# A change to a kernel

A Trainium2 kernel in raw Bass. Each change is traced through the code before it is run; then its result is given, and at the end why.

## The inputs

The reference program's inputs, by name, type and shape:

~~~text
x: float32 [32, 64, 256]
ctx_512: float32 [32, 64, 64]
L0_attn_conv_w: float32 [256, 1, 4]
L0_attn_conv_b: float32 [256]
L0_attn_x_proj_w: float32 [160, 256]
L0_attn_dt_proj_w: float32 [256, 128]
L0_attn_dt_proj_b: float32 [256]
L0_attn_A_log: float32 [256, 16]
L0_attn_D_param: float32 [256]
L0_xattn_Wq: float32 [2048, 256]
L0_xattn_w_kc_q: float32 [16, 128, 192]
L0_xattn_w_kc_kv: float32 [16, 128, 64]
L0_xattn_W_qr: float32 [16, 192, 64]
L0_xattn_W_kr: float32 [16, 64, 64]
L0_xattn_Wo: float32 [256, 2048]
L0_ffn_gate_w: float32 [8, 256]
L0_ffn_w1: float32 [8, 256, 176]
L0_ffn_w2: float32 [8, 176, 256]
L0_ffn_w3: float32 [8, 256, 176]
L0_ffn_sw1: float32 [256, 176]
L0_ffn_sw2: float32 [176, 256]
L0_ffn_sw3: float32 [256, 176]
~~~

## The kernel

This version passes the check below. Parts that the changes do not touch are left out, as marked.

~~~python
import numpy as np
import concourse.bass as bass
import concourse.mybir as mybir
from contextlib import ExitStack
P = 128
D = 256
KD = D // P
T_ALL, SEQ = 2048, 64
GT = 512
NG = T_ALL // GT
TT = GT // P
NB = GT // SEQ
NBP = NB // 2
NS, RANK, TAPS = 16, 128, 4
H, DC, DQ, R = 16, 64, 192, 64
# ... lines 16 to 23 left out
LOG_FLOOR = 1e-38
# ... lines 25 to 34 stand in the diff
    first = sum(UNITS[:step])
    return range(first, first + UNITS[step]) if ahead else range(0)
LN_PARTS = (1, 1, 2)
# ... lines 38 to 51 stand in the diff
FOLD_Q = (3, 3, 3, 3, 2, 2)
# ... lines 53 to 62 left out
def w13_at(n):
    first = sum(k for at, k in W13_AT.items() if at < n)
    return range(first, first + W13_AT.get(n, 0))
# ... lines 66 to 72 stand in the diff
QUERY_AT = (9, 11, 12)
# ... lines 74 to 85 left out
    def at(self, name, n):
        return self[name], n + CREDIT_OF.get(name, 0)
class Steps:
    def __init__(self, eng, s, name, per):
        self.eng, self.s, self.name, self.per, self.k, self.base = eng, s, name, per, 0, 0
    def start(self, round_):
        assert self.k in (0, self.per), (self.k, self.per)
        self.base, self.k = round_ * self.per, 0
        return self
    def mark(self, instruction):
        self.k += 1
        instruction.then_inc(self.s[self.name], 1)
    def at(self, k):
        return self.s.at(self.name, self.base + k)
    def link(self, instruction):
        self.mark(instruction)
        self.eng.wait_ge(*self.at(self.k))
def build(nc, a, out):
# ... lines 104 to 106 left out
    with ctx:
        def sb(name, shape, dt=f32):
            return ctx.enter_context(nc.sbuf_tensor(name, shape, dt))
        def sem(name):
            return ctx.enter_context(nc.semaphore(name))
# ... lines 112 to 116 left out
        conv_w = sb("conv_w", [P, KD, TAPS])
        vecs = sb("vecs", [P, 3, KD])
        conv_b, dt_b, d_par = vecs[:, 0, :], vecs[:, 1, :], vecs[:, 2, :]
# ... lines 120 to 133 left out
        x_raws = [sb(f"x_raw{k}", [P, TT, D]) for k in range(2)]
        x1 = sb("x1", [P, TT, D])
        x2 = sb("x2", [P, TT, D])
        ln_stats = [sb(f"ln_stats{k}", [P, TT, 6]) for k in range(3)]
        ln_mv = [sb(f"ln_mv{k}", [P, TT, 2]) for k in range(3)]
        ln_s = [sb(f"ln_s{k}", [P, 3, TT]) for k in range(3)]
        conv_in = sb("conv_in", [P, KD, NB, SEQ + TAPS - 1])
        xc = [sb(f"xc{k}", [P, KD, GT]) for k in range(2)]
        dt_ = [sb(f"dt{k}", [P, KD, GT]) for k in range(2)]
# ... lines 143 to 147 left out
        bc_parts = [sb(f"bc_parts{k}", [96, GT], bf16) for k in range(2)]
        fa, fb = sb("fa", [P, KD, GT]), sb("fb", [P, KD, GT])
        xn1 = fa[:, :, :].rearrange("p k t -> p (k t)").rearrange("p (t d) -> p t d", t=TT)
        th_c = fb
        dt_raw = fb[:, 1, :]
# ... lines 153 to 159 stand in the diff
        bd = sb("bd", [P, NB, P])
        kb = sb("kb", [P, NB, P])
        region = sb("region", [P, REGION])
        at = [0]
# ... lines 164 to 189 left out
        xn3 = region[:, 0:TT * D].rearrange("p (t d) -> p t d", t=TT)
# ... lines 191 to 196 left out
        bank = [ctx.enter_context(nc.psum_tensor(f"bank{i}", [P, GT], f32)) for i in range(8)]
# ... lines 198 to 201 left out
        tail_ps = [bank[0], bank[1]]
        w13_ps = [bank[6], bank[7]]
        def front_ps(g):
            x1t, dt_and_bc, z = ((0, 1), (0, 1), (2, 0)) if g == 0 else ((2, 2), (2, 2), (2, 2))
            return [[bank[i] for i in part_] for part_ in (x1t, dt_and_bc, z)]
        def hu_ps(use):
            return bank[(3, 4, 5, 6, 2)[use]] if use < 5 else bank[3 + (use - 5) % 3]
# ... lines 209 to 217 stand in the diff
            ffn act_g pool_act pe_w2 pe_prep1 pe_prep2 pe_prep3 prep2_out prep3_out""".split()
# ... lines 219 to 229 left out
        def loads_of(g, n):
# ... lines 231 to 236 stand in the diff
            for name, c in CREDIT["sync"].items():
                sp.sem_inc(s[name], c)
            def load(name, dst, src):
                sp.dma_start(dst, src).then_inc(s[name], 16)
            def load_x(g):
                if g >= 2:
                    sp.wait_ge(*s.at("tail", (g - 1) * TAIL_N))
                load(f"ld_x_{g % 2}", x_raws[g % 2][:, :, :], a["x"][bass.ds(g * GT, GT), :].rearrange("(n p) d -> p n d", p=P))
            def load_ctx(g):
                sp.wait_ge(*s.at("kv", g * KV_N))
                src = a["ctx"][bass.ds(g * GT, GT), :].rearrange("(b l) d -> l b d", l=SEQ)
# ... lines 248 to 346 left out
        def _(pool):
# ... lines 348 to 360 left out
            def rstd(k, g):
                dve_sem, pool_sem = LN_SEM[k]
                for part_ in range(LN_PARTS[k]):
                    ts = slice(part_ * TT // LN_PARTS[k], (part_ + 1) * TT // LN_PARTS[k])
# ... lines 365 to 368 left out
            def rope_keys(g):
# ... lines 370 to 379 left out
                kv.link(nc.gpsimd.tensor_tensor(kr[:, :, :], kr[:, :, :], cos, ALU.mult))
                for rows, cols in ((slice(0, SEQ), slice(0, DC)), (slice(SEQ, P), slice(DC, P))):
# ... lines 382 to 393 stand in the diff
                pool.wait_ge(*s.at("softmax", n * SM_N + SM_N))
                pool.wait_ge(*s.at("pe_at", n))
                inv = sm_s[:, 2, :].unsqueeze(2).to_broadcast([P, NB, SEQ])
                nc.gpsimd.tensor_tensor(sh, ex, inv, ALU.mult).then_inc(s["pool_at"], 1)
            def ffn_tile(g, m):
                n = g * MT + m
                pool.wait_ge(*s.at("ffn", (n + 1) * FFN_N))
# ... lines 401 to 413 stand in the diff
                    unit(g + 1, n)
                for n in states(PRE_TOO, ahead):
                    unit(g + 1, n)
                for p in range(HP):
                    norm(g, p)
                    if further and "ln" in FRONT[p]:
                        rstd(0, g + 2)
                    for n in states(PAIR0 + p, ahead):
                        unit(g + 1, n)
                rstd(2, g)
                for n in states(LN_SLOT, ahead):
# ... lines 425 to 433 stand in the diff
                    if ahead and m == TAIL_C:
                        pool.wait_ge(*s.at("unit", (g + 2) * NS * UNIT_N))
                        add_y(g + 1, NS - 2)
# ... lines 437 to 440 left out
        def _(act):
            for name, c in CREDIT["scalar"].items():
                act.sem_inc(s[name], c)
            def evict(dst, src, name):
# ... lines 445 to 454 stand in the diff
            def front_dt_raw(g):
                act.wait_ge(*s.at("pe_proj", 2 * g + 1))
                evict(dt_raw, front_ps(g)[1][0][:, :], "act_dt_raw")
            def front_bc(g):
# ... lines 459 to 473 stand in the diff
                for k in range(KD):
                    dst = da[:, n % 2, k, :].rearrange("p (b t) -> p b t", b=NB)[:, :, 1:]
                    src = dt_[g % 2][:, k, :].rearrange("p (b t) -> p b t", b=NB)[:, :, 1:]
                    nc.scalar.activation(dst, src, ACT.Exp, scale=a_neg[:, k, n:n + 1]).then_inc(s["act_da"], 1)
# ... lines 478 to 515 left out
            def ffn_tile(g, m):
# ... lines 517 to 519 left out
                nc.scalar.activation(th_f[:, m % 2, :], hu_ps(2 * m)[:, :], ACT.Tanh,
                                     scale=0.5).then_inc(s["act_tf"], 1)
# ... lines 522 to 527 left out
            nc.scalar.mul(minus_id[:, :], ident[:, :], -1.0).then_inc(s["minus_ready"], 1)
# ... lines 529 to 542 stand in the diff
                act.wait_ge(*s.at("pe_prep1", hd + 1))
# ... lines 544 to 570 left out
            for n in range(NS):
# ... lines 572 to 581 left out
                for m in w13_at(n):
# ... lines 583 to 641 stand in the diff
                act.wait_ge(*s.at("pe_logit", g + 1))
                nc.scalar.activation(gt[0][:, :, :], r3[:, 0:TT * E].rearrange("p (t e) -> p t e", e=E),
                                     ACT.Exp, scale=-1.0).then_inc(s["act_ge"], 1)
                for m in range(MT):
# ... lines 646 to 651 left out
                    if m >= 2:
# ... lines 653 to 658 stand in the diff
                if ahead:
# ... lines 660 to 663 left out
        def _(dve):
            for name, c in CREDIT["vector"].items():
# ... lines 666 to 672 stand in the diff
                ts = slice(tiles[0], tiles[-1] + 1)
                step = ln[k].start(n)
                for t in tiles:
                    step.mark(V.bn_stats(st[:, t, :], x[:, t, :]))
                dve.wait_ge(*step.at(len(tiles)))
                step.mark(V.memset(w[:, 2, ts], 0.0))
                for t in tiles:
                    step.mark(V.bn_aggr(mv[:, t, :], st[:, t, :]))
                dve.wait_ge(*step.at(2 * len(tiles) + 1))
                step.mark(V.tensor_scalar(w[:, 0, ts], mv[:, ts, 1], EPS, None, ALU.add))
                if meanwhile:
                    meanwhile()
                dve.wait_ge(*s.at(LN_SEM[k][1], n + 1))
                step.link(V.tensor_tensor(w[:, 2, ts], w[:, 1, ts], w[:, 1, ts], ALU.mult))
# ... lines 687 to 782 stand in the diff
                                                0.0, ALU.mult, ALU.add))
            tail_s = Steps(dve, s, "tail", TAIL_N)
            def tail_rest(g):
                rest, last = h[:, (NS - 2) % SLOTS], h[:, (NS - 1) % SLOTS]
                dve.wait_ge(*s.at("hc", (g + 1) * NS))
                V.tensor_tensor(last, last, rest, ALU.add).then_inc(s["y_tail"], 1)
                dve.wait_ge(*s.at("y_tail", 1))
# ... lines 790 to 803 stand in the diff
                    dve.wait_ge(*s.at("pe_w13", MT))
# ... lines 805 to 812 stand in the diff
                    for m in range(MT - RING, MT):
                        dve.wait_ge(*s.at(f"st_w13_{m % RING}", 16 * (m // RING + 1)))
                for k in range(KD):
                    V.tensor_tensor(x_lo[:, k, :], tail_ps[k][:, :], x_hi[:, k, :].bitcast(f32),
                                    ALU.subtract).then_inc(s["hq_lo"], 1)
            def x3_lo(g, j):
                dve.wait_ge(*s.at("act_x3t", 2 * g + j + 1))
                cols = slice(j * GT // 2, (j + 1) * GT // 2)
                V.tensor_tensor(x_lo[:, :, cols], x3_ps[j][:, :].rearrange("p (k n) -> p k n", k=KD),
                                x_hi[:, :, cols].bitcast(f32), ALU.subtract).then_inc(s["x3_lo"], 1)
# ... lines 823 to 895 left out
            V.tensor_scalar(conv_w[:, :, :], conv_w[:, :, :], 0.5, None, ALU.mult).then_inc(s["conv_scaled"], 1)
            V.tensor_scalar(conv_b, conv_b, 0.5, None, ALU.mult).then_inc(s["conv_scaled"], 1)
            dve.wait_ge(*s.at("conv_scaled", 2))
            dve.wait_ge(*s.at("mem_set", 8))
# ... lines 900 to 911 stand in the diff
                    front[FILL_FRONT[n]](1)
            dve.wait_ge(*s.at("gate_split", 1))
            V.tensor_tensor(gate_lo[:, :, :], gate_w[:, :, :], gate_hi[:, :, :].bitcast(f32),
# ... lines 915 to 921 stand in the diff
                dve.wait_ge(*s.at("pe_w2", (g + 1) * MT))
                for j, b in enumerate(w2_ps):
                    V.tensor_tensor(x2[:, 2 * j:2 * j + 2, :], x2[:, 2 * j:2 * j + 2, :],
                                    b[:, :].rearrange("p (t d) -> p t d", t=2), ALU.add).then_inc(s["x2_ready"], 1)
            def body(g, ahead, further):
# ... lines 927 to 943 left out
                for j in range(2):
                    dve.wait_ge(*s.at("pe_wo", 2 * g + j + 1))
                    V.tensor_tensor(x2[:, 2 * j:2 * j + 2, :], x1[:, 2 * j:2 * j + 2, :],
# ... lines 947 to 953 stand in the diff
                route(g)
                route_parts(g)
                ffn_tile(g, 0)
                for m in range(MT):
                    if m:
# ... lines 959 to 972 stand in the diff
                body(g, g + 1 < NG, g + 2 < NG)
            final_add(NG - 1)
        @block.tensor
        def _(pe):
# ... lines 977 to 986 left out
            def to_channels(xn, banks, name, tiles=range(TT)):
                for k in range(KD):
                    for t in tiles:
                        last = nc.tensor.transpose(banks[k][:, t * P:(t + 1) * P], xn[:, t, k * P:(k + 1) * P],
# ... lines 991 to 1003 stand in the diff
                last.then_inc(s["pe_x1t"], 1)
            def front_proj(g, part_):
# ... lines 1006 to 1011 stand in the diff
                group(front_ps(g)[1][part_][0:rows, :], [(w[:, k, :], xc[g % 2][:, k, :]) for k in range(KD)], "pe_proj")
            def front_z(g, k):
                pe.wait_ge(*s.at("act_dt_raw", g + 1))
                if g and k == 0:
                    pe.wait_ge(*s.at("act_bc_part", g + 1))
# ... lines 1017 to 1022 stand in the diff
                    pe.wait_ge(*s.at("bc_split", (g + 1) * SPLIT_N))
# ... lines 1024 to 1026 left out
                if g * NS + n:
                    pe.wait_ge(*s.at("unit", (g * NS + n - 1) * UNIT_N + 1))
                group(bc_ps[:, :], [(sel_bc[:, n, :], bc_parts[g % 2][:, :])], "pe_b")
# ... lines 1030 to 1035 stand in the diff
                if n:
# ... lines 1037 to 1051 stand in the diff
                pe.wait_ge(*s.at("ffn", g * MT * FFN_N))
# ... lines 1053 to 1142 left out
            def ffn_up(g, m, w, further):
# ... lines 1144 to 1146 left out
                if use < 5:
# ... lines 1148 to 1160 stand in the diff
                        last = nc.tensor.transpose(x3_ps[j][:, at_:at_ + P], xn3[:, 2 * j + t, k * P:(k + 1) * P],
                                                   ident[:, :])
                last.then_inc(s["pe_x3t"], 1)
            def logits(g, j):
                pe.wait_ge(*s.at("x3_lo", 2 * g + j + 1))
# ... lines 1166 to 1244 left out
            for n in range(NS):
# ... lines 1246 to 1262 left out
                    send(0, 1)
# ... lines 1264 to 1272 stand in the diff
            pe.wait_ge(*s.at("gate_split", 2))
# ... lines 1274 to 1276 left out
            def body(g, ahead, further):
# ... lines 1278 to 1282 left out
                for p in range(HP):
# ... lines 1284 to 1294 stand in the diff
                    elif p > 2:
# ... lines 1296 to 1299 left out
                    if p + 1 < HP:
# ... lines 1301 to 1311 stand in the diff
                for p in range(HP - 2):
# ... lines 1313 to 1434 left out
~~~

## The check

Each version is built for the chip and then run in the instruction-level simulator with its race detector on. The run must end, and the outputs must be finite and agree with the reference within bounds. A version can fail by a data race, a semaphore race, a deadlock, NaN or inf, wrong values, a read of memory that it has not written, or a refusal by the build. The simulator fills memory that was never written with NaN and refuses most reads of bytes that still belong to an earlier tile.

## Change 1, to the kernel above

~~~diff
--- before.py
+++ after.py
@@ -25,10 +25,10 @@
 EPS = 1e-5
 UNITS = [1, 1, 1, 0, 1, 1, 1, 0, 1, 1, 0, 1, 1, 1, 1, 1, 1, 1, 1, 0, 0, 0, 0, 0]
 PRE, PRE_TOO, PAIR0, LN_SLOT, TILE0 = 0, 1, 2, HP + 2, HP + 3
-TAIL_C, TAIL_Y, TAIL_LN = 8, 9, 10
-FRONT = [["ln"], ["conv"], ["silu"], ["split"], ["abs"], ["log1p"], [], ["series"]]
-DT_AT = 8
-FILL_FRONT = {1: "ln", 3: "conv", 5: "silu", 7: "split", 9: "abs", 11: "log1p", 12: "series", 13: "dt"}
+TAIL_C, TAIL_LN = 8, 10
+FRONT = [["ln"], [], ["conv"], ["silu"], ["split"], ["third_part"], [], []]
+SERIES_AT, DT_AT = 8, 10
+FILL_FRONT = {1: "ln", 4: "conv", 6: "silu", 8: "split", 9: "third_part", 14: "series", 15: "dt"}
 X3_EARLY = 1
 assert len(UNITS) == TILE0 + MT and sum(UNITS) == NS
 def states(step, ahead):
@@ -38,14 +38,14 @@
 def ln_var(k):
     return 2 * TT // LN_PARTS[k] + 2
 def ln_out(k):
-    return 3 * TT // LN_PARTS[k] + 6
-CONV_N = KD * TAPS
+    return 2 * TT // LN_PARTS[k] + 7
+CONV_N = KD * (TAPS - 1)
 SPLITS = HP + MT
-SP_M, SP_DT, SP_N = 1, 12, 13
+SP_C, SP_U, SP_MASK, SP_SUM, SP_DT, SP_N = 2, 3, 7, 8, 9, 10
 SMALL = 1 / 64
 SPLIT_N = 4
 UNIT_N = 4
-TAIL_YT, TAIL_X1, TAIL_N = 2, 4, 4
+TAIL_N = 2
 KV_N = 5
 PROD_N = QT
 SM_MAX, SM_N = 1, 2
@@ -66,7 +66,7 @@
 PREP2_AT = 7
 SLOTS = 3
 def y_n(g):
-    return NS - 1 if g else NS - 3
+    return NS if g else NS - 2
 def y_base(g):
     return sum(y_n(i) for i in range(g))
 DOWN_LAG = 4
@@ -153,7 +153,6 @@
         bc_r = fb[0:96, 0, :]
         bc_hi = fa[0:96, 0, 0:GT // 2].bitcast(bf16)
         sp_e, sp_c = fa, fb
-        yt = v
         xn2 = h[:, 0].rearrange("p k t -> p (k t)").rearrange("p (t d) -> p t d", t=TT)
         x_hi, x_lo = sb("x_hi", [P, KD, GT], f32r), sb("x_lo", [P, KD, GT], f32r)
         kr = sb("kr", [P, NB, DC])
@@ -209,9 +208,9 @@
         names = """ld_ident ld_const ld_mix ld_prep1 ld_prep2 ld_x_0 ld_x_1 ld_c ld_w13_0 ld_w13_1 ld_w13_2 ld_w13_3 ld_w2_0 ld_w2_1 ld_w2_2 out_done
             gate_split hq_lo x3_lo minus_ready
             fold_hi pe_fold fold_lo w13_hi pe_w13 w13_lo st_w_0 st_w_1 st_w_2 st_w13_0 st_w13_1 st_w13_2 st_w13_3 ld_w_0 ld_w_1 ld_w_2
-            mem_set a_ready conv_scaled ln1 ln2 ln3 pow1 pow2 pow3
-            pe_x1t act_conv_in conv act_tanh xc_ready pe_proj act_dt_raw act_bc_hi act_bc_part bc_split
-            pe_z act_z softplus act_e act_ln pe_b pe_c act_da unit hc y_tail y_add
+            mem_set a_ready conv_scaled ln1 ln2 ln3 act_xn1 act_xn2 act_xn3 pow1 pow2 pow3
+            pe_x1t act_tap act_conv_in conv act_tanh xc_ready pe_proj act_dt_raw act_bc_hi act_bc_part bc_split
+            pe_z act_z act_abs softplus act_e act_ln act_w act_q y_init pe_b pe_c act_da unit hc y_tail y_add
             tail pe_yt pe_x2t act_hq
             kv pe_kv act_kb pe_qb prod_done pe_qp act_qp pe_sc softmax act_ex pool_at pe_at act_at pe_ctx
             act_ctx pe_wo x2_ready pe_x3t act_x3t pe_logit act_ge gate pe_comb act_comb pe_hu pe_g act_tf
@@ -231,6 +230,24 @@
             slot = n % SLOT3
             return f"ld_w_{slot}", (g * len(range(slot, SPLITS, SLOT3)) + n // SLOT3 + 1) * 16
         block = ctx.enter_context(nc.Block())
+        def soft_c(eng, E_, g):
+            e, c, w = sp_e[:, :, :], sp_c[:, :, :], u[g % 2][:, :, :]
+            eng.wait_ge(*s.at("act_w", (g + 1) * 2))
+            E_.tensor_tensor(w, e, w, ALU.subtract).then_inc(s["softplus"], 1)
+            eng.wait_ge(*s.at("softplus", g * SP_N + 1))
+            eng.wait_ge(*s.at("act_ln", g + 1))
+            E_.tensor_tensor(c, c, w, ALU.add).then_inc(s["softplus"], 1)
+        def soft_u(eng, E_, g):
+            series = u[g % 2][:, :, :]
+            eng.wait_ge(*s.at("act_q", g + 1))
+            E_.tensor_tensor(series, series, sp_e[:, :, :], ALU.mult).then_inc(s["softplus"], 1)
+        def soft_sum(eng, E_, g):
+            eng.wait_ge(*s.at("softplus", g * SP_N + SP_MASK))
+            E_.tensor_tensor(sp_c[:, :, :], sp_c[:, :, :], u[g % 2][:, :, :], ALU.add).then_inc(s["softplus"], 1)
+        def soft_out(eng, E_, g):
+            eng.wait_ge(*s.at("softplus", g * SP_N + SP_DT))
+            E_.tensor_tensor(u[g % 2][:, :, :], dt_[g % 2][:, :, :], xc[g % 2][:, :, :],
+                             ALU.mult).then_inc(s["softplus"], 1)
         LN_SEM = [("ln1", "pow1"), ("ln2", "pow2"), ("ln3", "pow3")]
         @block.sync
         def _(sp):
@@ -382,12 +399,15 @@
                     kv.link(nc.gpsimd.tensor_tensor(bd[rows, :, cols], kr[rows], kr_t[rows], ALU.add))
             def unit(g, n):
                 last = n - 2
-                if 1 <= last <= NS - 3:
+                if 0 <= last <= NS - 3:
                     pool.wait_ge(*s.at("unit", (g * NS + n - 1) * UNIT_N + 4))
                     add_y(g, last)
             def add_y(g, n):
                 pool.wait_ge(*s.at("hc", g * NS + n + 1))
-                pool.wait_ge(*s.at("y_add", y_base(g) + n - 1))
+                if n:
+                    pool.wait_ge(*s.at("y_add", y_base(g) + n))
+                else:
+                    pool.wait_ge(*s.at("y_init", (g + 1) * KD))
                 nc.gpsimd.tensor_tensor(y[:, :, :], y[:, :, :], h[:, n % SLOTS], ALU.add).then_inc(s["y_add"], 1)
             def norm(g, p):
                 n = g * HP + p
@@ -401,13 +421,28 @@
                 pool.wait_ge(*s.at("act_g", n + 1))
                 nc.gpsimd.tensor_tensor(act_h[:, m, :], th_f[:, m % 2, :], gw[:, m % 2, :],
                                         ALU.mult).then_inc(s["pool_act"], 1)
+            def front_c(g):
+                soft_c(pool, nc.gpsimd, g)
+            def front_u(g):
+                soft_u(pool, nc.gpsimd, g)
+            def front_sum(g):
+                soft_sum(pool, nc.gpsimd, g)
+            def front_out(g):
+                soft_out(pool, nc.gpsimd, g)
             rstd(0, 0)
             pool.wait_ge(*s.at("ld_const", 80))
             rope_keys(0)
             for n in range(NS):
                 unit(0, n)
-                if FILL_FRONT.get(n) == "ln":
+                if n == 1:
                     rstd(0, 1)
+                if n == 12:
+                    front_c(1)
+                if n == 13:
+                    front_u(1)
+                if n == 14:
+                    front_sum(1)
+            front_out(1)
             rstd(1, 0)
             def body(g, ahead, further):
                 for n in states(PRE, ahead):
@@ -425,9 +460,17 @@
                     unit(g + 1, n)
                 if ahead:
                     rope_keys(g + 1)
+                if further:
+                    front_c(g + 2)
                 for m in range(MT):
+                    if further and m == 2:
+                        front_u(g + 2)
                     if ahead and m == TAIL_LN:
                         rstd(1, g + 1)
+                    if further and m == SERIES_AT + 2:
+                        front_sum(g + 2)
+                    if further and m == DT_AT + 1:
+                        front_out(g + 2)
                     ffn_tile(g, m)
                     for n in states(TILE0 + m, ahead):
                         unit(g + 1, n)
@@ -445,10 +488,19 @@
                 nc.scalar.activation(dst, src, ACT.Copy).then_inc(s[name], 1)
             act.wait_ge(*s.at("ld_mix", 7 * 16))
             nc.scalar.activation(a_neg[:, :, :], a_neg[:, :, :], ACT.Exp).then_inc(s["a_ready"], 1)
+            def normed(k, g, x, xn, part_=0):
+                n = g * LN_PARTS[k] + part_
+                act.wait_ge(*s.at(f"ln{k + 1}", (n + 1) * ln_out(k)))
+                for t in range(part_ * TT // LN_PARTS[k], (part_ + 1) * TT // LN_PARTS[k]):
+                    nc.scalar.activation(xn[:, t, :], x[:, t, :], ACT.Identity, bias=ln_s[k][:, 2, t:t + 1],
+                                         scale=ln_s[k][:, 1, t:t + 1]).then_inc(s[f"act_xn{k + 1}"], 1)
             def front_conv_in(g, k):
                 act.wait_ge(*s.at("pe_x1t", g * KD + k + 1))
-                evict(conv_in[:, k, :, TAPS - 1:], front_ps(g)[0][k][:, :].rearrange("p (b t) -> p b t", b=NB),
-                      "act_conv_in")
+                src = front_ps(g)[0][k][:, :].rearrange("p (b t) -> p b t", b=NB)
+                nc.scalar.activation(u[g % 2][:, k, :].rearrange("p (b t) -> p b t", b=NB), src, ACT.Identity,
+                                     bias=conv_b[:, k:k + 1],
+                                     scale=conv_w[:, k, TAPS - 1:TAPS]).then_inc(s["act_tap"], 1)
+                evict(conv_in[:, k, :, TAPS - 1:], src, "act_conv_in")
             def front_tanh(g):
                 act.wait_ge(*s.at("conv", (g + 1) * CONV_N))
                 nc.scalar.activation(th_c[:, :, :], u[g % 2][:, :, :], ACT.Tanh).then_inc(s["act_tanh"], 1)
@@ -459,15 +511,36 @@
                 act.wait_ge(*s.at("pe_proj", 2 * g + 2))
                 evict(bc_hi, front_ps(g)[1][1][0:96, :], "act_bc_hi")
                 evict(bc_parts[g % 2][0:32, :], front_ps(g)[1][1][0:32, :], "act_bc_part")
+            def front_casts(g):
+                act.wait_ge(*s.at("bc_split", g * SPLIT_N + 1))
+                nc.scalar.activation(bc_parts[g % 2][32:64, :], bc_r[32:64, :], ACT.Copy).then_inc(s["bc_split"], 1)
+                nc.scalar.activation(bc_hi[64:96], bc_r[64:96, :], ACT.Copy).then_inc(s["bc_split"], 1)
             def front_z(g, k):
                 act.wait_ge(*s.at("pe_z", g * KD + k + 1))
-                nc.scalar.activation(dt_[g % 2][:, k, :], front_ps(g)[2][k][:, :], ACT.Identity,
+                z = front_ps(g)[2][k][:, :]
+                nc.scalar.activation(dt_[g % 2][:, k, :], z, ACT.Identity,
                                      bias=dt_b[:, k:k + 1]).then_inc(s["act_z"], 1)
+                act.wait_ge(*s.at("bc_split", (g + 1) * SPLIT_N))
+                nc.scalar.activation(sp_e[:, k, :], z, ACT.Abs, bias=dt_b[:, k:k + 1]).then_inc(s["act_abs"], 1)
             def front_log(g):
-                act.wait_ge(*s.at("softplus", g * SP_N + SP_M))
-                nc.scalar.activation(sp_e[:, :, :], sp_e[:, :, :], ACT.Exp).then_inc(s["act_e"], 1)
+                e, c, w = sp_e[:, :, :], sp_c[:, :, :], u[g % 2][:, :, :]
+                act.wait_ge(*s.at("act_abs", (g + 1) * KD))
+                nc.scalar.activation(e, e, ACT.Exp, scale=-1.0).then_inc(s["act_e"], 1)
                 act.wait_ge(*s.at("act_e", g + 1))
-                nc.scalar.activation(u[g % 2][:, :, :], sp_e[:, :, :], ACT.Ln, bias=1.0).then_inc(s["act_ln"], 1)
+                nc.scalar.activation(w, e, ACT.Copy, bias=1.0).then_inc(s["act_w"], 1)
+                act.wait_ge(*s.at("act_w", 2 * g + 1))
+                nc.scalar.activation(w, w, ACT.Copy, bias=-1.0).then_inc(s["act_w"], 1)
+                nc.scalar.activation(c, e, ACT.Ln, bias=1.0).then_inc(s["act_ln"], 1)
+            def front_third(g):
+                act.wait_ge(*s.at("softplus", g * SP_N + SP_C))
+                nc.scalar.activation(u[g % 2][:, :, :], sp_e[:, :, :], ACT.Copy, bias=1 / 3,
+                                     scale=-1 / 4).then_inc(s["act_q"], 1)
+            def init_y(g):
+                act.wait_ge(*s.at("xc_ready", g + 1))
+                act.wait_ge(*s.at("pe_yt", g))
+                for k in range(KD):
+                    nc.scalar.activation(y[:, k, :], xc[g % 2][:, k, :], ACT.Copy,
+                                         scale=d_par[:, k:k + 1]).then_inc(s["y_init"], 1)
             def decay(g, n):
                 act.wait_ge(*s.at("unit", before(g, NS, n, 2) * UNIT_N))
                 act.wait_ge(*s.at("softplus", g * SP_N + SP_DT))
@@ -529,14 +602,20 @@
             act.wait_ge(*s.at("a_ready", 1))
             nc.scalar.mul(a_neg[:, :, :], a_neg[:, :, :], -1.0).then_inc(s["a_ready"], 1)
             act.wait_ge(*s.at("a_ready", 2))
+            normed(0, 0, x_raws[0], xn1)
+            act.wait_ge(*s.at("conv_scaled", 2))
+            act.wait_ge(*s.at("mem_set", 8))
             for k in range(KD):
                 front_conv_in(0, k)
             front_tanh(0)
             front_dt_raw(0)
             front_bc(0)
+            front_casts(0)
             for k in range(KD):
                 front_z(0, k)
             front_log(0)
+            init_y(0)
+            front_third(0)
             def folded(hd):
                 return bank[3 + hd % 3][:, 0:KD * DQ].rearrange("p (k c) -> p k c", k=KD)
             def fold_hi(hd):
@@ -583,59 +662,73 @@
                     w13_lo(m)
                 for p in pairs_at(n):
                     fold_pair(p)
-                for k in range(KD) if n == 2 else ():
-                    front_conv_in(1, k)
-                if n == 4:
+                if n == 2:
+                    normed(0, 1, x_raws[1], xn1)
+                    for k in range(KD):
+                        front_conv_in(1, k)
+                if n == 5:
                     front_tanh(1)
-                if n == 6:
+                if n == 7:
                     front_dt_raw(1)
                     front_bc(1)
-                for k in range(KD) if n == 8 else ():
+                if n == 9:
+                    front_casts(1)
+                for k in range(KD) if n == 10 else ():
                     front_z(1, k)
-                if n == 10:
+                if n == 11:
                     front_log(1)
+                if n == 13:
+                    front_third(1)
+            normed(1, 0, x1, xn2)
             tail_hq(0)
             keys(0)
             def body(g, ahead, further):
+                if ahead:
+                    init_y(g + 1)
                 for n in states(PRE, ahead):
                     decay(g + 1, n)
                 for n in states(PRE_TOO, ahead):
                     decay(g + 1, n)
                 for p in range(HP):
                     pair_qp(g, p)
-                    if further and p == 1:
+                    if further and p == 2:
                         front_conv_in(g + 2, 0)
-                    if further and p == 3:
+                    if further and p == 4:
                         front_dt_raw(g + 2)
-                    if further and p == 4:
+                    if further and p == 5:
+                        front_casts(g + 2)
+                    if further and p == 6:
                         front_z(g + 2, 0)
                     if p % 2 == 0 and p:
                         pair_at(g, p - 1)
                     elif p > 2:
                         half_ctx(g, (p - 3) // 2, 1)
-                    if further and p == 2:
+                    if further and p == 3:
                         front_tanh(g + 2)
                     pair_exp(g, p)
                     if p % 2:
                         pair_at(g, p - 1)
-                    if further and p == 1:
+                    if further and p == 2:
                         front_conv_in(g + 2, 1)
-                    if further and p == 3:
+                    if further and p == 4:
                         front_bc(g + 2)
-                    if further and p == 4:
+                    if further and p == 6:
                         front_z(g + 2, 1)
                     if p % 2 == 0 and p:
                         half_ctx(g, p // 2 - 1, 0)
                     for n in states(PAIR0 + p, ahead):
                         decay(g + 1, n)
-                    if further and p == 5:
-                        front_log(g + 2)
+                    if further and p == 1:
+                        normed(0, g + 2, x_raws[g % 2], xn1)
                 pair_at(g, HP - 1)
                 for j in range(2):
                     half_ctx(g, HP // 2 - 1, j)
                 for n in states(LN_SLOT, ahead):
                     decay(g + 1, n)
+                if further:
+                    front_log(g + 2)
                 for j in range(2):
+                    normed(2, g, x2, xn3, j)
                     act.wait_ge(*s.at("pe_x3t", 2 * g + j + 1))
                     evict(x_hi[:, :, j * GT // 2:(j + 1) * GT // 2],
                           x3_ps[j][:, :].rearrange("p (k n) -> p k n", k=KD), "act_x3t")
@@ -653,6 +746,10 @@
                         ffn_gate(g, m - 1)
                     for n in now:
                         decay(g + 1, n)
+                    if further and m == 1:
+                        front_third(g + 2)
+                    if ahead and m == TAIL_LN:
+                        normed(1, g + 1, x1, xn2)
                 if ahead:
                     tail_hq(g + 1)
                 ffn_gate(g, MT - 1)
@@ -666,7 +763,7 @@
                 dve.sem_inc(s[name], c)
             V = nc.vector
             ln = [Steps(dve, s, LN_SEM[k][0], ln_out(k)) for k in range(3)]
-            def layernorm(k, g, x, xn, part_=0, meanwhile=None):
+            def layernorm(k, g, x, part_=0, meanwhile=None):
                 st, mv, w = ln_stats[k], ln_mv[k], ln_s[k]
                 n = g * LN_PARTS[k] + part_
                 tiles = range(part_ * TT // LN_PARTS[k], (part_ + 1) * TT // LN_PARTS[k])
@@ -687,96 +784,74 @@
                 step.link(V.tensor_tensor(w[:, 2, ts], w[:, 2, ts], w[:, 0, ts], ALU.mult))
                 step.link(V.tensor_scalar(w[:, 2, ts], w[:, 2, ts], -0.5, 1.5, ALU.mult, ALU.add))
                 step.link(V.tensor_tensor(w[:, 1, ts], w[:, 2, ts], w[:, 1, ts], ALU.mult))
-                for t in tiles:
-                    step.mark(V.tensor_scalar(xn[:, t, :], x[:, t, :], mv[:, t, 0:1], w[:, 1, t:t + 1],
-                                              ALU.subtract, ALU.mult))
+                step.mark(V.scalar_tensor_tensor(out=w[:, 2, ts], in0=mv[:, ts, 0], scalar=-1.0, in1=w[:, 1, ts],
+                                                 op0=ALU.mult, op1=ALU.mult))
             def front_ln(g, meanwhile=None):
                 dve.wait_ge(*s.at(f"ld_x_{g % 2}", (g // 2 + 1) * 16))
-                layernorm(0, g, x_raws[g % 2], xn1, meanwhile=meanwhile)
+                layernorm(0, g, x_raws[g % 2], meanwhile=meanwhile)
             conv = Steps(dve, s, "conv", CONV_N)
             def front_conv(g):
                 conv.start(g)
                 dve.wait_ge(*s.at("act_conv_in", (g + 1) * KD))
-                for j in range(TAPS):
+                dve.wait_ge(*s.at("act_tap", (g + 1) * KD))
+                for j in range(TAPS - 1):
                     for k in range(KD):
                         o = u[g % 2][:, k, :].rearrange("p (b t) -> p b t", b=NB)
-                        i_ = conv_in[:, k, :, j:j + SEQ]
                         if j:
                             dve.wait_ge(*conv.at(KD * (j - 1) + k + 1))
-                            conv.mark(V.scalar_tensor_tensor(out=o, in0=i_, scalar=conv_w[:, k, j:j + 1], in1=o,
-                                                             op0=ALU.mult, op1=ALU.add))
-                        else:
-                            conv.mark(V.tensor_scalar(o, i_, conv_w[:, k, 0:1], conv_b[:, k:k + 1],
-                                                      ALU.mult, ALU.add))
+                        conv.mark(V.scalar_tensor_tensor(out=o, in0=conv_in[:, k, :, j:j + SEQ],
+                                                         scalar=conv_w[:, k, j:j + 1], in1=o,
+                                                         op0=ALU.mult, op1=ALU.add))
             def front_silu(g):
                 dve.wait_ge(*s.at("act_tanh", g + 1))
                 V.scalar_tensor_tensor(out=xc[g % 2][:, :, :], in0=th_c[:, :, :], scalar=1.0, in1=u[g % 2][:, :, :],
                                        op0=ALU.add, op1=ALU.mult).then_inc(s["xc_ready"], 1)
-            split = Steps(dve, s, "bc_split", SPLIT_N)
-            soft = Steps(dve, s, "softplus", SP_N)
             def front_split(g):
-                split.start(g)
                 dve.wait_ge(*s.at("act_bc_hi", g + 1))
                 dve.wait_ge(*s.at("act_bc_part", g + 1))
-                parts = bc_parts[g % 2]
-                split.link(V.tensor_tensor(bc_r, front_ps(g)[1][1][0:96, :], bc_hi, ALU.subtract))
-                split.mark(V.tensor_copy(parts[32:64, :], bc_r[32:64, :]))
-                split.link(V.tensor_copy(bc_hi[64:96], bc_r[64:96, :]))
-                split.mark(V.tensor_tensor(parts[64:96, :], bc_r[64:96, :], bc_hi[64:96], ALU.subtract))
-            def front_abs(g):
-                soft.start(g)
-                dve.wait_ge(*s.at("act_z", (g + 1) * KD))
-                dve.wait_ge(*s.at("bc_split", (g + 1) * SPLIT_N))
-                zs = dt_[g % 2][:, :, :]
-                soft.mark(V.scalar_tensor_tensor(out=sp_e[:, :, :], in0=zs, scalar=-1.0, in1=zs,
-                                                 op0=ALU.mult, op1=ALU.min))
-            def front_log1p(g):
-                dve.wait_ge(*s.at("act_e", g + 1))
+                V.tensor_tensor(bc_r, front_ps(g)[1][1][0:96, :], bc_hi, ALU.subtract).then_inc(s["bc_split"], 1)
+            def front_third_part(g):
+                dve.wait_ge(*s.at("bc_split", g * SPLIT_N + 3))
+                V.tensor_tensor(bc_parts[g % 2][64:96, :], bc_r[64:96, :], bc_hi[64:96],
+                                ALU.subtract).then_inc(s["bc_split"], 1)
+            def front_series(g):
                 e, c, series = sp_e[:, :, :], sp_c[:, :, :], u[g % 2][:, :, :]
-                soft.link(V.tensor_scalar(c, e, 1.0, -1.0, ALU.add, ALU.add))
-                soft.link(V.tensor_tensor(c, e, c, ALU.subtract))
-                dve.wait_ge(*s.at("act_ln", g + 1))
-                soft.link(V.tensor_tensor(c, series, c, ALU.add))
-                soft.link(V.tensor_scalar(series, e, -1 / 4, 1 / 3, ALU.mult, ALU.add))
-                soft.link(V.tensor_tensor(series, series, e, ALU.mult))
-            def front_series(g):
-                e, series = sp_e[:, :, :], u[g % 2][:, :, :]
-                for c in (-1 / 2, 1.0):
-                    soft.link(V.scalar_tensor_tensor(out=series, in0=series, scalar=c, in1=e,
-                                                     op0=ALU.add, op1=ALU.mult))
-                soft.mark(V.scalar_tensor_tensor(out=series, in0=e, scalar=SMALL, in1=series,
-                                                 op0=ALU.is_lt, op1=ALU.mult))
+                dve.wait_ge(*s.at("softplus", g * SP_N + SP_U))
+                for i_, k in enumerate((-1 / 2, 1.0)):
+                    V.scalar_tensor_tensor(out=series, in0=series, scalar=k, in1=e, op0=ALU.add,
+                                           op1=ALU.mult).then_inc(s["softplus"], 1)
+                    dve.wait_ge(*s.at("softplus", g * SP_N + SP_U + i_ + 1))
+                V.scalar_tensor_tensor(out=series, in0=e, scalar=SMALL, in1=series, op0=ALU.is_lt,
+                                       op1=ALU.mult).then_inc(s["softplus"], 1)
+                V.scalar_tensor_tensor(out=c, in0=e, scalar=SMALL, in1=c, op0=ALU.is_ge,
+                                       op1=ALU.mult).then_inc(s["softplus"], 1)
             def front_dt(g):
-                e, c, series, dt = sp_e[:, :, :], sp_c[:, :, :], u[g % 2][:, :, :], dt_[g % 2][:, :, :]
-                soft.link(V.scalar_tensor_tensor(out=c, in0=e, scalar=SMALL, in1=c, op0=ALU.is_ge, op1=ALU.mult))
-                soft.link(V.tensor_tensor(c, c, series, ALU.add))
-                soft.link(V.scalar_tensor_tensor(out=dt, in0=dt, scalar=0.0, in1=c, op0=ALU.max, op1=ALU.add))
-                soft.link(V.tensor_tensor(series, dt, xc[g % 2][:, :, :], ALU.mult))
+                dt = dt_[g % 2][:, :, :]
+                dve.wait_ge(*s.at("softplus", g * SP_N + SP_SUM))
+                V.scalar_tensor_tensor(out=dt, in0=dt, scalar=0.0, in1=sp_c[:, :, :], op0=ALU.max,
+                                       op1=ALU.add).then_inc(s["softplus"], 1)
             steps = Steps(dve, s, "unit", UNIT_N)
             def times_c(g, n):
                 dve.wait_ge(*s.at("pe_c", g * NS + n + 1))
                 c = dtc_ps[:, :].unsqueeze(1).to_broadcast([P, KD, GT])
-                V.tensor_tensor(h[:, n % SLOTS] if n else y[:, :, :], h[:, n % SLOTS], c,
-                                ALU.mult).then_inc(s["hc"], 1)
+                V.tensor_tensor(h[:, n % SLOTS], h[:, n % SLOTS], c, ALU.mult).then_inc(s["hc"], 1)
             def unit(g, n):
                 steps.start(g * NS + n)
+                if n == 0:
+                    dve.wait_ge(*s.at("softplus", (g + 1) * SP_N))
                 dve.wait_ge(*s.at("pe_b", g * NS + n + 1))
                 b = bc_ps[:, :].unsqueeze(1).to_broadcast([P, KD, GT])
                 steps.mark(V.tensor_tensor(v[:, :, :], u[g % 2][:, :, :], b, ALU.mult))
                 if n:
                     times_c(g, n - 1)
-                elif g:
-                    dve.wait_ge(*s.at("tail", g * TAIL_N))
                 dve.wait_ge(*s.at("act_da", (g * NS + n + 1) * KD))
                 d3 = da[:, n % 2].rearrange("p k (b t) -> p (k b) t", b=NB)[:, :, 1:]
                 steps.mark(V.tensor_scalar(d3, d3, LOG_FLOOR, None, ALU.max))
                 dve.wait_ge(*steps.at(1))
                 steps.mark(V.tensor_scalar(v[:, :, :], v[:, :, :], LOG_FLOOR, None, ALU.max))
                 dve.wait_ge(*steps.at(3))
-                if n > SLOTS:
-                    dve.wait_ge(*s.at("y_add", y_base(g) + n - SLOTS))
-                elif n == SLOTS:
-                    dve.wait_ge(*s.at("hc", g * NS + 1))
+                if n >= SLOTS:
+                    dve.wait_ge(*s.at("y_add", y_base(g) + n - SLOTS + 1))
                 steps.link(V.tensor_tensor_scan(h[:, n % SLOTS].rearrange("p k t -> p (k t)"),
                                                 da[:, n % 2].rearrange("p k t -> p (k t)"),
                                                 v[:, :, :].rearrange("p k t -> p (k t)"),
@@ -790,14 +865,8 @@
                 dve.wait_ge(*s.at("y_add", y_base(g + 1)))
                 V.tensor_tensor(y[:, :, :], y[:, :, :], last, ALU.add).then_inc(s["y_tail"], 1)
                 dve.wait_ge(*s.at("y_tail", 2))
-            def tail_y(g):
+            def tail_ln(g):
                 tail_s.start(g)
-                dve.wait_ge(*s.at("y_add", y_base(g + 1)))
-                for k in range(KD):
-                    tail_s.mark(V.scalar_tensor_tensor(out=yt[:, k, :], in0=xc[g % 2][:, k, :],
-                                                       scalar=d_par[:, k:k + 1], in1=y[:, k, :],
-                                                       op0=ALU.mult, op1=ALU.add))
-            def tail_ln(g):
                 dve.wait_ge(*s.at("pe_yt", g + 1))
                 if g == 0:
                     dve.wait_ge(*s.at("w13_hi", MT))
@@ -805,8 +874,8 @@
                 for j in range(2):
                     tail_s.mark(V.tensor_tensor(x1[:, 2 * j:2 * j + 2, :], x_raws[g % 2][:, 2 * j:2 * j + 2, :],
                                                 tail_ps[j][:, :].rearrange("p (t d) -> p t d", t=2), ALU.add))
-                dve.wait_ge(*tail_s.at(TAIL_X1))
-                layernorm(1, g, x1, xn2)
+                dve.wait_ge(*tail_s.at(TAIL_N))
+                layernorm(1, g, x1)
             def hq_lo(g):
                 dve.wait_ge(*s.at("act_hq", (g + 1) * KD))
                 if g == 0:
@@ -900,12 +969,15 @@
             front_conv(0)
             front_silu(0)
             front_split(0)
-            front_abs(0)
-            front_log1p(0)
+            front_third_part(0)
+            soft_c(dve, V, 0)
+            soft_u(dve, V, 0)
             front_series(0)
+            soft_sum(dve, V, 0)
             front_dt(0)
+            soft_out(dve, V, 0)
             front = {"ln": front_ln, "conv": front_conv, "silu": front_silu, "split": front_split,
-                     "abs": front_abs, "log1p": front_log1p, "series": front_series, "dt": front_dt}
+                     "third_part": front_third_part, "series": front_series, "dt": front_dt}
             for n in range(NS):
                 unit(0, n)
                 if n in FILL_FRONT:
@@ -915,7 +987,6 @@
                             ALU.subtract).then_inc(s["gate_split"], 1)
             times_c(0, NS - 1)
             tail_rest(0)
-            tail_y(0)
             tail_ln(0)
             hq_lo(0)
             def final_add(g):
@@ -947,7 +1018,7 @@
                                     q_ps[j][:, :].rearrange("p (t d) -> p t d", t=2),
                                     ALU.add).then_inc(s["x2_ready"], 1)
                     dve.wait_ge(*s.at("x2_ready", g * 4 + j + 1))
-                    layernorm(2, g, x2, xn3, j, (lambda: x3_lo(g, 0)) if j else None)
+                    layernorm(2, g, x2, j, (lambda: x3_lo(g, 0)) if j else None)
                 for n in states(LN_SLOT, ahead):
                     unit(g + 1, n)
                 x3_lo(g, 1)
@@ -959,14 +1030,14 @@
                         ffn_tile(g, m)
                     for n in states(TILE0 + m, ahead):
                         unit(g + 1, n)
-                    if further and m == DT_AT:
-                        front["dt"](g + 2)
                     if ahead and m == TAIL_C:
                         times_c(g + 1, NS - 1)
-                    if ahead and m == TAIL_Y:
-                        tail_y(g + 1)
+                    if further and m == SERIES_AT:
+                        front_series(g + 2)
                     if ahead and m == TAIL_LN:
                         tail_ln(g + 1)
+                    if further and m == DT_AT:
+                        front_dt(g + 2)
                 if ahead:
                     hq_lo(g + 1)
             for g in range(NG):
@@ -991,13 +1062,15 @@
                                                    ident[:, :])
                 last.then_inc(s[name], 1)
             def front_x1t(g, k):
-                pe.wait_ge(*s.at("ln1", (g + 1) * ln_out(0)))
+                pe.wait_ge(*s.at("act_xn1", (g + 1) * TT))
                 if g == 1:
                     pe.wait_ge(*s.at("act_z", KD))
+                    pe.wait_ge(*s.at("act_abs", KD))
                 elif g:
                     pe.wait_ge(*s.at("x2_ready", (g - 2) * 4))
                 if g and k:
                     pe.wait_ge(*s.at("act_conv_in", g * KD + 1))
+                    pe.wait_ge(*s.at("act_tap", g * KD + 1))
                 for t in range(TT):
                     last = nc.tensor.transpose(front_ps(g)[0][k][:, t * P:(t + 1) * P], xn1[:, t, k * P:(k + 1) * P],
                                                ident[:, :])
@@ -1006,6 +1079,7 @@
                 if part_ == 0:
                     pe.wait_ge(*s.at("xc_ready", g + 1))
                     pe.wait_ge(*s.at("act_conv_in", (g + 1) * KD))
+                    pe.wait_ge(*s.at("act_tap", (g + 1) * KD))
                 elif g:
                     pe.wait_ge(*s.at("act_dt_raw", g + 1))
                 rows, w = ((P, xp_dt), (96, xp_bc))[part_]
@@ -1017,6 +1091,7 @@
                     pe.wait_ge(*s.at("bc_split", g * SPLIT_N + 1))
                 elif g:
                     pe.wait_ge(*s.at("act_z", g * KD + 1))
+                    pe.wait_ge(*s.at("act_abs", g * KD + 1))
                 group(front_ps(g)[2][k][:, :], [(dtw[:, k * P:(k + 1) * P], dt_raw)], "pe_z")
             def send_b(g, n):
                 if n == 0:
@@ -1030,6 +1105,7 @@
             def send_c(g, n):
                 if g == 0 and n == 0:
                     pe.wait_ge(*s.at("act_z", KD))
+                    pe.wait_ge(*s.at("act_abs", KD))
                 pe.wait_ge(*s.at("hc", g * NS + n))
                 group(dtc_ps[:, :], [(sel_bc[:, NS + n, :], bc_parts[g % 2][:, :])], "pe_c")
             def send(g, n):
@@ -1037,15 +1113,18 @@
                     send_c(g, n - 1)
                 send_b(g, n)
             def tail_yt(g):
-                pe.wait_ge(*s.at("tail", g * TAIL_N + TAIL_YT))
+                if g:
+                    pe.wait_ge(*s.at("y_add", y_base(g + 1)))
+                else:
+                    pe.wait_ge(*s.at("y_tail", 2))
                 for t in range(TT):
                     for k in range(KD):
                         at_ = (t % 2) * D + k * P
-                        last = nc.tensor.transpose(tail_ps[t // 2][:, at_:at_ + P], yt[:, k, t * P:(t + 1) * P],
+                        last = nc.tensor.transpose(tail_ps[t // 2][:, at_:at_ + P], y[:, k, t * P:(t + 1) * P],
                                                    ident[:, :])
                 last.then_inc(s["pe_yt"], 1)
             def tail_x2t(g):
-                pe.wait_ge(*s.at("ln2", (g + 1) * ln_out(1)))
+                pe.wait_ge(*s.at("act_xn2", (g + 1) * TT))
                 to_channels(xn2, tail_ps, "pe_x2t")
             def keys(g):
                 pe.wait_ge(*s.at("kv", (g + 1) * KV_N))
@@ -1148,13 +1227,14 @@
                     pe.wait_ge(*s.at("x3_lo", 2 * g + 2))
                     if further:
                         pe.wait_ge(*s.at("act_z", (g + 3) * KD))
+                        pe.wait_ge(*s.at("act_abs", (g + 3) * KD))
                 else:
                     last_m, last_w = divmod(use - (5 if use < 8 else 3), 2)
                     pe.wait_ge(*s.at("ffn", (g * MT + last_m) * FFN_N + last_w + 1))
                 group(hu_ps(use)[:, :], [pair for k in range(KD) for pair in passes(hi[:, w, k, :], lo[:, w, k, :], k)],
                       "pe_hu" if w else None)
             def x3_rows(g, j):
-                pe.wait_ge(*s.at("ln3", (g * 2 + j + 1) * ln_out(2)))
+                pe.wait_ge(*s.at("act_xn3", g * TT + 2 * (j + 1)))
                 for k in range(KD):
                     for t in range(2):
                         at_ = (2 * k + t) * P
@@ -1264,9 +1344,9 @@
                 for k in range(KD):
                     if n == 2:
                         front_x1t(1, k)
-                    if n == 6:
+                    if n == 7:
                         front_proj(1, k)
-                    if n == 8:
+                    if n == 10:
                         front_z(1, k)
             tail_yt(0)
             tail_x2t(0)
@@ -1284,11 +1364,11 @@
                     latent_query(g, p)
                     for n in states(PAIR0 + p - 1, ahead)[1:] if p else ():
                         send(g + 1, n)
-                    if further and p == 1:
+                    if further and p == 2:
                         front_x1t(g + 2, 0)
-                    if further and p == 3:
+                    if further and p == 4:
                         front_proj(g + 2, 0)
-                    if further and p == 4:
+                    if further and p == 6:
                         front_z(g + 2, 0)
                     if p % 2 == 0 and p:
                         weights_t(g, p - 1)
@@ -1301,11 +1381,11 @@
                         query(g, p + 1)
                     for n in states(PAIR0 + p, ahead)[:1]:
                         send(g + 1, n)
-                    if further and p == 1:
+                    if further and p == 2:
                         front_x1t(g + 2, 1)
-                    if further and p == 3:
+                    if further and p == 4:
                         front_proj(g + 2, 1)
-                    if further and p == 4:
+                    if further and p == 6:
                         front_z(g + 2, 1)
                     if p % 2 == 0 and p:
                         context(g, p // 2 - 1, 0)
~~~

### Trace

1. The hunks, in order.
- Constants: `ln_out` 2T+7, `CONV_N` 6, `SP_N` 10, `TAIL_N` 2, `y_n` 14 or 16, and new `FRONT`/`FILL_FRONT` slots.
- `yt` (alias of `v`) goes.
- Eight semaphores are added: `act_xn1..3`, `act_tap`, `act_abs`, `act_w`, `act_q`, `y_init`.
- `soft_c/u/sum/out` run on DVE for g=0 and on Pool afterwards (`fa`, `fb`, `u`, `dt_`).
- Pool: `add_y` starts at n=0.
- ACT: `normed`, last conv tap, casts, Abs, log correction, `front_third`, `init_y`.
- DVE: shorter layernorm, conv and tail; `times_c` is always in place in `h`.
- PE: waits are renamed, `tail_yt` reads `y`, front slots move.

2. Layernorm count. With T tiles: T `bn_stats`, 1 memset, T `bn_aggr`, 1 add, 4 links, 1 final `scalar_tensor_tensor`, which is 2T+7. That is 15 for k=0,1 and 11 for each half of k=2. `ln_out` agrees. The last op reads `w[:, 1, ts]` after a link and writes -mean*rstd, so `Identity` with that bias and scale `w[:, 1]` gives (x-mean)*rstd.

3. Normalised rows. `normed` increments `act_xn` once per tile. `front_x1t` waits `(g + 1) * TT`. `x3_rows` waits `g * TT + 2 * (j + 1)`, which is 2 and 4 for g=0. Could the k=2 halves deadlock with `meanwhile`? DVE's `x3_lo(g, 0)` needs `act_x3t` 2g+1. ACT's j=0 pass needs the first-half `ln3` count, already reached, and `pe_x3t` 2g+1, which PE's `x3_rows(g, 0)` gives after `act_xn3`. No cycle.

4. `xn1` is `fa`, also `sp_e`. Can ACT overwrite it while softplus g-1 still reads? The last `e` reads are the two masks in `front_series` on DVE. `front_ln(g)` follows on DVE after `front_dt(g-1)`, which waited `SP_SUM`, and `SP_SUM` followed Pool's work. `normed` waits that `ln1`. `xn2` in `h[:, 0]` collides with state 15's slot (15%3=0), but `tail_ln` waits `pe_yt`, and `tail_yt` waits all `y_add`, or `y_tail` 2 for g=0. Closed.

5. Conv. ACT writes w3*x+b into `u`, after `conv_scaled` 2. The slice `TAPS - 1:` of `conv_in` is exactly the source, so the fourth tap needs no padding. DVE's j=0..2 gives 6 marks, and the waits `KD * (j - 1) + k + 1` cover the same k. Is `u[g % 2]` still read by units of g-2? For g=2, unit(0,15) precedes `tail_rest(0)`, `y_tail` and `pe_yt` in DVE order, and body 0 comes after those. PE's next write of the shared bank waits both `act_conv_in` and `act_tap`.

6. BC split. Subtract gives 4g+1, the two ACT casts bring 4g+3, and `front_third_part` waits 4g+3 and brings 4g+4. The Abs into `sp_e`, which overlays `bc_hi`, waits `(g + 1) * SPLIT_N`. For g=1: DVE split after unit 8, ACT casts at n=9, third part after unit 9, z at n=10. The order is consistent. In the body: p=4, 5, 5, 6.

7. Softplus counts. `soft_c` gives 1 and 2, `soft_u` 3, the series 4 and 5, the masks 6 and 7, sum 8, dt 9, product 10. The constants match. `front_third` overwrites `u` only after `SP_C` = 2, when w has been consumed. `soft_u` waits `act_q`. Ln overwrites all of `fb`, including `dt_raw` and `bc_r`; `act_abs` for both k implies both `pe_z` groups and the full split. The masked c was made at count 2, and its mask follows the wait for 5. `soft_out` waits 9, hence after the sum's read of `u`. Each cross-engine increment follows a wait on its predecessor, and both mask increments are needed for 7. The arithmetic is e-((e+1)-1)+ln(1+e), as before.

8. Scheduling for g=1. ACT logs at n=11. Pool's `front_c` at 12 needs `act_w` 4. ACT's third at 13 needs `softplus` 12. Pool's `front_u` at 13 follows. DVE's series comes after unit 14. Pool's unit 14 adds state 12 before it enters `front_sum`, so DVE unit 15, needing `y_add` 13, is not blocked. `front_dt` after unit 15 needs 18, and `front_out` follows Pool's loop. `unit(1,0)` waits 20. No cycle.

9. Scheduling in the body. HP=8, so TILE0=11 and MT=13. ACT logs before the tiles, Pool `front_c` waits for that, ACT third is at m=1, Pool `front_u` at m=2, DVE series at m=8. Pool at m=10 first does `rstd(1, g + 1)`, then `front_sum`; DVE at m=10 does `tail_ln`, then `front_dt`, in matching order. Pool's product is at m=11. All indices are below 13.

10. Does ACT's `normed(1, g + 1)` at m=10 block something DVE needs? It waits for DVE's `tail_ln` after DVE tile 10. ACT has by then issued tile 10's tanh and gate 9. Gate 10 comes later. Pool waits both `ffn` and `act_g`. Whether DVE's tile 10 or PE's place for `tail_yt` needs gate 10 lies in omitted lines; the printed lines show no such need.

11. `y`. `init_y` writes D*xc for both k; `add_y(g, 0)` waits `(g + 1) * KD`. Before overwriting, ACT waits `pe_yt` g: for body 0, `init_y(1)` waits 1, the transposes of group 0. Later adds wait `y_base + n`. Group 0: Pool adds 0..13 (14), and `tail_rest` adds 14 and 15. Later groups: 0..13, `NS - 2` and, in an omitted line, the last; the old count of 15 for states 1..15 rises by one to 16.

12. `h` slots. State n now waits `y_add` base+n-2, the addition of state n-3. For n=3 that is 1, from Pool's `unit(0, 2)`, which waits `unit` 8 and `hc` 1. For n=15 it is 13. The removed `tail` wait protected `y` and `yt` against PE; `yt` is gone, and `y` is covered by `pe_yt`. Slot 0 at n=0 must follow PE's read of `xn2`: `hq_lo` waits `act_hq`, downstream of `pe_x2t`.

13. Other reuse. `load_x(g)` waits `(g - 1) * TAIL_N`, with two tail marks, so group g-2 is finished; its ACT read in `normed` was earlier. `xc[g % 2]` is rewritten at p=3 of body g; `init_y(g)` precedes in ACT order before `act_tanh`, and `soft_out(g)` precedes through `unit(g, 0)`. In PSUM, `front_z` k=1 and `x1t(1)` wait `act_abs` as well as `act_z`, so bank 2 has no overlapping reader; `hu` use 4 waits both. `tail_ps` banks 0 and 1 are written after the last `hc`.

14. Legality. Pool's new operands are all SBUF, as the Trainium skill's PSUM page demands by denying GpSimd any PSUM access. ACT's cast slices start at partitions 32 and 64. ACT may read PSUM and takes `[P, 1]` bias and scale. Same-engine dependencies (Exp, w+1, w-1) have semaphore waits between them, which the skill's VectorE page shows are needed for such reads. No SBUF buffer grows.

15. Weighing. No fault is found. The riskiest new access is ACT's write of `xn1` over `sp_e`, closed by `normed`'s wait on `ln1` after DVE's `front_dt`. The residual risk is the ACT stall at m=10 against omitted FFN lines. The forecast is a pass.

Verdict before the run: it passes the check (chance of passing: 86 in 100).

### Result

The version passed the check.

## Why change 1 passed

A near version failed with a data race:

~~~text
RaceCondition: Serialization hazard (Pool instruction with Q7 core 2 reading SBUF partitions 32-47 then Pool instruction with Q7 core 0 reading SBUF partitions 32-47): the earlier instruction is Pool instruction #30 and engine Pool is only synchronized with Pool instructions through #29 when the current instruction issues; two Q7 cores both reading, or both writing, the same 16 SBUF partitions at the same time can corrupt data and hang the Pool engine (seen on trn2 hardware). Make the Pool engine wait for the earlier instruction's completion before it issues the current one.
Earlier instruction:
[cut]
~~~

From that version to this one (the hunks that bear on the fault; 14 others are left out):

~~~diff
--- before.py
+++ after.py
@@ -422,12 +422,4 @@
                 nc.gpsimd.tensor_tensor(act_h[:, m, :], th_f[:, m % 2, :], gw[:, m % 2, :],
                                         ALU.mult).then_inc(s["pool_act"], 1)
-            def front_split(g):
-                pool.wait_ge(*s.at("bc_split", g * SPLIT_N + 1))
-                parts = bc_parts[g % 2]
-                nc.gpsimd.tensor_copy(parts[32:64, :], bc_r[32:64, :]).then_inc(s["bc_split"], 1)
-                nc.gpsimd.tensor_copy(bc_hi[64:96], bc_r[64:96, :]).then_inc(s["bc_split"], 1)
-                pool.wait_ge(*s.at("bc_split", g * SPLIT_N + 3))
-                nc.gpsimd.tensor_tensor(parts[64:96, :], bc_r[64:96, :], bc_hi[64:96],
-                                        ALU.subtract).then_inc(s["bc_split"], 1)
             def front_c(g):
                 soft_c(pool, nc.gpsimd, g)
@@ -441,19 +433,15 @@
             pool.wait_ge(*s.at("ld_const", 80))
             rope_keys(0)
-            front_split(0)
             for n in range(NS):
                 unit(0, n)
                 if n == 1:
                     rstd(0, 1)
-                if n == 8:
-                    front_split(1)
-                if n == 11:
+                if n == 12:
                     front_c(1)
-                if n == 12:
+                if n == 13:
                     front_u(1)
-                if n == 13:
+                if n == 14:
                     front_sum(1)
-                if n == 14:
-                    front_out(1)
+            front_out(1)
             rstd(1, 0)
             def body(g, ahead, further):
@@ -468,8 +456,4 @@
                     for n in states(PAIR0 + p, ahead):
                         unit(g + 1, n)
-                    if further and p == 4:
-                        front_split(g + 2)
-                    if further and p == 7:
-                        front_c(g + 2)
                 rstd(2, g)
                 for n in states(LN_SLOT, ahead):
@@ -526,4 +512,8 @@
                 evict(bc_hi, front_ps(g)[1][1][0:96, :], "act_bc_hi")
                 evict(bc_parts[g % 2][0:32, :], front_ps(g)[1][1][0:32, :], "act_bc_part")
+            def front_casts(g):
+                act.wait_ge(*s.at("bc_split", g * SPLIT_N + 1))
+                nc.scalar.activation(bc_parts[g % 2][32:64, :], bc_r[32:64, :], ACT.Copy).then_inc(s["bc_split"], 1)
+                nc.scalar.activation(bc_hi[64:96], bc_r[64:96, :], ACT.Copy).then_inc(s["bc_split"], 1)
             def front_z(g, k):
                 act.wait_ge(*s.at("pe_z", g * KD + k + 1))
@@ -816,4 +811,8 @@
                 dve.wait_ge(*s.at("act_bc_part", g + 1))
                 V.tensor_tensor(bc_r, front_ps(g)[1][1][0:96, :], bc_hi, ALU.subtract).then_inc(s["bc_split"], 1)
+            def front_third_part(g):
+                dve.wait_ge(*s.at("bc_split", g * SPLIT_N + 3))
+                V.tensor_tensor(bc_parts[g % 2][64:96, :], bc_r[64:96, :], bc_hi[64:96],
+                                ALU.subtract).then_inc(s["bc_split"], 1)
             def front_series(g):
                 e, c, series = sp_e[:, :, :], sp_c[:, :, :], u[g % 2][:, :, :]
~~~

The easiest break was putting the BC split's partition slices on Pool. The near version did so: `nc.gpsimd.tensor_copy(parts[32:64, :], bc_r[32:64, :])`. Counted from its start partition, core 0 there reads partitions 32-47. An operand starting at 0 gives those partitions to core 2, which is the message's pair. `front_split` waited only on `bc_split`, which does not show that the preceding Pool instruction is complete. That instruction was likely the `add_y` before `front_split(1)`; the cut message does not name it.

This version issues the two copies on ACT in `front_casts` and the subtraction on DVE in `front_third_part`, ordered by `bc_split` g * SPLIT_N + 1 and + 3. Neither engine has Q7 cores. Pool's new work (`soft_c`, `soft_u`, `soft_sum`, `soft_out`, the added `add_y`) takes all 128 partitions from 0, so each core keeps its own 16. The remaining visible slice, `bd[rows, :, cols]` with rows from `SEQ`, stands between `kv.link` calls, each of which makes Pool wait for its instruction.

The deciding rule, two cores both reading, or both writing, the same 16 partitions counted from the operand's start, comes from the message. The GPSIMD page supports only the missing barrier between consecutive Pool instructions.

The trace in hindsight. The forecast was right. Steps 6 and 7 decided it: `bc_split` closes at 4 per group and `softplus` at 10, with each reader behind its count. One sentence of step 12 is false: the removed `tail` wait did not protect `y` and `yt` against PE. In the old code PE read only `yt`, and `unit` wrote its alias `v` before that wait; `yt` was protected by `tail_ln`'s wait on `pe_yt`. What kept the old first `times_c`, which wrote `y`, behind `tail_y`'s reads of `y` on DVE was already `tail_ln`'s wait on `pe_yt`, since PE's transposes had waited for `TAIL_YT`; `tail_ln`'s later wait on `TAIL_X1` was the same count that the removed wait asked for again. The step's conclusion stands, since `y` is now covered by `pe_yt`. The trace did not reach the near version's risk: step 14 checked that Pool's operands are in SBUF and noted ACT's slices at 32 and 64, but never compared start partitions of successive Pool instructions. The code closes that gap, since the added Pool operands start at 0. Step 10 rested on omitted FFN lines and step 11 on the omitted later add; the pass settles the simulated deadlock doubt and the count of 16. Chip behaviour was not run.

To carry over. When elementwise work moves to or from Pool, compare the start partition of each Pool operand with those of the Pool instructions before it.
